# A change to a kernel

A Trainium2 kernel in Tile for eight cores. Each change is traced through the code before it is run; then its result is given, and at the end why.

## The inputs

From the reference program:

~~~python
kernel_name = 'mk_macaron_d1_jaxref_r8_591c04'
~~~

The reference program's inputs, by name, type and shape, before any split over the cores:

~~~text
L0_attn_x: bfloat16 [4, 512, 128]
L0_attn_Wa: bfloat16 [128, 16]
L0_attn_ba: bfloat16 [16]
L0_attn_We: bfloat16 [128, 16]
L0_attn_be: bfloat16 [16]
L0_attn_Wi: bfloat16 [128, 128]
L0_attn_Wo: bfloat16 [128, 128]
L0_attn_Wv: bfloat16 [128, 128]
L0_attn_Wout: bfloat16 [128, 128]
L0_attn_chi: bfloat16 [16]
L0_attn_beta_p: bfloat16 [16]
L0_attn_iv_p: bfloat16 [16]
L0_attn_ov_p: bfloat16 [16]
L0_ffn_gate_w: bfloat16 [128, 8]
L0_ffn_Wg: bfloat16 [8, 128, 256]
L0_ffn_Wu: bfloat16 [8, 128, 256]
L0_ffn_Wd: bfloat16 [8, 256, 128]
~~~

## The kernel

This version passes the check below.

~~~python
from contextlib import ExitStack
import ml_dtypes
import numpy as np
import concourse.bass as bass
import concourse.tile as tile
from concourse import mybir
from concourse.libnrt import (
    PhysicalAddress,
    get_dma_mask_from_physical,
    logical_to_physical_core_id,
    TRN2_NUM_CORES_PER_NODE as NODE,
)
BF = mybir.dt.bfloat16
F16 = mybir.dt.float16
F32 = mybir.dt.float32
ALU = mybir.AluOpType
AF = mybir.ActivationFunctionType
AX = mybir.AxisListType.X
N_ROUNDS = 5
STEP = [16.0 ** -(r + 1) for r in range(N_ROUNDS)]
SAFE = 64.0
def input_shard_spec():
    return {"L0_attn_x": (("core_a", "core_b"), None, None)}
def _consts():
    p = np.arange(128)
    j = p % 16
    c32 = np.zeros((128, 17), np.float32)
    c32[:, 0] = j * STEP[0]
    c32[p, 1 + p // 8] = 1.0
    c16 = np.zeros((128, 2, 128), np.float16)
    for i in p:
        c16[i, 0, i ^ 4] = -1.0 if i % 8 < 4 else 1.0
    c16[p, 1, p // 8] = 1.0
    cbf = np.zeros((128, 512 + 8 * N_ROUNDS), np.float32)
    for r in range(N_ROUNDS):
        for k in p[j > 0]:
            cbf[k, 512 + 8 * r + k // 16] = STEP[r]
        if r + 1 < N_ROUNDS:
            for k in p:
                for m in range(k - k % 16, k - k % 16 + 16):
                    first = -(m % 16) * STEP[1] if r == 0 else 15 * (m % 16) * STEP[r + 1]
                    cbf[k, 128 * r + m] = -STEP[r] if k % 16 else first
    return c32, c16, cbf.astype(ml_dtypes.bfloat16)
def kernel(tc, ins, outs):
    nc = tc.nc
    out = outs[0]
    V, S, T, G = nc.vector, nc.scalar, nc.tensor, nc.gpsimd
    ET = mybir.EngineType
    def route(arm, rank):
        node = arm.logical - arm.logical % 8
        pd = logical_to_physical_core_id((node + rank) % NODE, arm.node_id_4, trn_type="TRN2")
        pa = PhysicalAddress.from_phys(pd, node_id=arm.node_id_4)
        return pa, get_dma_mask_from_physical(arm.pa.phys, pd)
    def peer_send(cc, dst, src, sem):
        n = None
        for arm in tc.SwitchCoreId([ET.Pool], n=4 * NODE):
            pa, mask = route(arm, arm.logical % 8 ^ 1)
            k = bin(mask).count("1")
            assert n in (None, k)
            n = k
            cc.remote_dma(dst, src, remote_sem=sem, pid=pa.pnc, routing_id=pa.rid, dma_engine_mask=mask)
        cc.wait_inc(sem, n, acquire=[dst])
    c32_np, c16_np, cbf_np = _consts()
    c32_d = nc.inline_tensor(c32_np, name="c32")
    cbf_d = nc.inline_tensor(cbf_np, name="cbf")
    c16_d = nc.inline_tensor(c16_np, name="c16")
    with (
        tc.sbuf_pool(name="const", bufs=1) as cp,
        tc.sbuf_pool(name="work", bufs=1) as wp,
        tc.sbuf_pool(name="rot", bufs=3) as rp,
        tc.sbuf_pool(name="probs", bufs=8) as pp,
        tc.psum_pool(name="psB", bufs=1) as pB,
        tc.psum_pool(name="psM", bufs=2) as pM,
        ExitStack() as phase,
    ):
        wrm = cp.tile([128, 512], BF, name="wrm")
        V.memset(wrm[:], 0.0)
        xb = cp.tile([128, 4, 128], BF, name="xb")
        S.preload_act_table_set("natural_log_exp_and_others")
        onesb = cp.tile([128, 128], BF, name="onesb")
        G.memset(onesb[:], 1.0)
        idb = cp.tile([128, 128], BF, name="idb")
        G.affine_select(out=idb[:], in_=onesb[:], pattern=[[-1, 128]], compare_op=ALU.is_equal, fill=0.0,
                        base=0, channel_multiplier=1)
        id16 = cp.tile([128, 128], F16, name="id16")
        G.tensor_copy(id16[:], idb[:])
        id16 = id16[:]
        id32 = cp.tile([128, 128], F32, name="id32")
        G.tensor_copy(id32[:], idb[:])
        id32 = id32[:]
        for arm in tc.SwitchCoreId([ET.SP], n=4 * NODE):
            halves = ins["L0_attn_x"][0].rearrange("(h p c) d -> p h c d", h=2, c=2)
            if arm.logical % 2:
                halves = halves[:, ::-1]
            nc.sync.dma_start(out=xb[:].rearrange("p (h c) d -> p h c d", h=2), in_=halves)
        gwb = cp.tile([128, 8], BF, name="gwb")
        nc.sync.dma_start(out=gwb[:], in_=ins["L0_ffn_gate_w"][:, :])
        c32 = cp.tile([128, 17], F32, name="c32s")
        c16 = cp.tile([128, 2, 128], F16, name="c16s")
        cbf = cp.tile([128, 512 + 8 * N_ROUNDS], BF, name="cbfs")
        wg = cp.tile([128, 8, 256], BF, name="wg")
        wu = cp.tile([128, 8, 256], BF, name="wu")
        wd = cp.tile([128, 8, 2, 128], BF, name="wd")
        def load_experts(q):
            es = slice(4 * q, 4 * q + 4)
            nc.sync.dma_start(out=wg[:, es], in_=ins["L0_ffn_Wg"][es].rearrange("e d i -> d e i"))
            nc.sync.dma_start(out=wu[:, es], in_=ins["L0_ffn_Wu"][es].rearrange("e d i -> d e i"))
            nc.sync.dma_start(out=wd[:, es], in_=ins["L0_ffn_Wd"][es].rearrange("e (p h) d -> p e h d", h=2))
        load_experts(0)
        nc.scalar.dma_start(out=c32[:], in_=c32_d[:, :])
        nc.scalar.dma_start(out=c16[:], in_=c16_d[:, :, :])
        prm = cp.tile([128, 4], BF, name="prm")
        for i, nm in enumerate(["L0_attn_beta_p", "L0_attn_iv_p", "L0_attn_ov_p", "L0_attn_chi"]):
            src = ins[nm][:].unsqueeze(1).unsqueeze(2).to_broadcast([16, 8, 1])
            nc.sync.dma_start(out=prm[:, i : i + 1], in_=src)
        nc.sync.dma_start(out=cbf[:], in_=cbf_d[:, :])
        load_experts(1)
        wqk = cp.tile([128, 2, 128], BF, name="wqk")
        nc.sync.dma_start(out=wqk[:, 0], in_=ins["L0_attn_Wi"][:, :])
        nc.sync.dma_start(out=wqk[:, 1], in_=ins["L0_attn_Wo"][:, :])
        wv = cp.tile([128, 160], BF, name="wv")
        nc.sync.dma_start(out=wv[:, 0:128], in_=ins["L0_attn_Wv"][:, :])
        nc.sync.dma_start(out=wv[:, 128:144], in_=ins["L0_attn_We"][:, :])
        nc.sync.dma_start(out=wv[:, 144:160], in_=ins["L0_attn_Wa"][:, :])
        wo = cp.tile([128, 128], BF, name="wo")
        nc.sync.dma_start(out=wo[:], in_=ins["L0_attn_Wout"][:, :])
        bias = cp.tile([128, 32], BF, name="bias")
        nc.sync.dma_start(out=bias[:, 0:16], in_=ins["L0_attn_be"][:].unsqueeze(0).to_broadcast([128, 16]))
        nc.sync.dma_start(out=bias[:, 16:32], in_=ins["L0_attn_ba"][:].unsqueeze(0).to_broadcast([128, 16]))
        ones32 = cp.tile([16, 1], F32, name="ones32")
        G.memset(ones32[:], 1.0)
        cen = cp.tile([128, 2, 8], BF, name="cen")
        eps = cp.tile([128, 1], F32, name="eps")
        G.memset(eps[:], 1e-5)
        va = [wp.tile([128, 2, 16, 10], F16, name=f"va{i}") for i in range(2)]
        for i in range(2):
            G.memset(va[i][:, :, :, 9:10], 1.0)
        affo = wp.tile([128, 2, 8], F32, name="affo")
        xTo = wp.tile([128, 256], F16, name="xTo")
        gath = wp.tile([128, 8, 256], BF, name="gath")
        for q in range(4):
            V.memzero(gath[:, 2 * q : 2 * q + 2])
        with tc.collective(
            replica_groups=[list(range(8))],
            shared_outs=[affo[:], xTo[:], gath[:]],
            sems=5,
        ) as cc, tc.manual_schedule(engines={ET.PE, ET.Activation, ET.DVE, ET.Pool}):
            def warm(n, cols=256):
                if not n:
                    return
                wps = pB.tile([128, 512], F32, name="wps", tag="at")
                for _ in range(n):
                    T.matmul(wps[:, 0:cols], lhsT=wrm[:, 0:128], rhs=wrm[:, 0:cols], start=True, stop=True)
            def warm2(n, cols):
                wps = pM.tile([128, 512], F32, name="wps", tag="m")
                for _ in range(n):
                    T.matmul(wps[:, 0:cols], lhsT=wrm[:, 0:128], rhs=wrm[:, 0:cols], start=True, stop=True)
            warm(4, 512)
            def bf16_parts(x, nm):
                parts = [wp.tile([128, 2, 128], BF, name=f"part{i}" + nm) for i in range(2)]
                G.tensor_copy(parts[0][:], x[:])
                G.tensor_tensor(out=parts[1][:], in0=x[:], in1=parts[0][:], op=ALU.subtract)
                return parts
            def rstd(rs, mv):
                S.activation(out=rs, in_=mv, func=AF.Ln, bias=eps[:])
                S.activation(out=rs, in_=rs, func=AF.Exp, scale=-0.5)
            def ffn(pF, x, nt, nm, tail, pads, st=None, xt=None):
                full = nt == 4
                mv = wp.tile([128, nt, 2], F32, name="mv" + nm)
                rs = wp.tile([128, nt], F32, name="rs" + nm)
                n = nt // 2
                if full:
                    xt = wp.tile([128, nt, 128], BF, name="xt" + nm)
                    raws = [pool.tile([128, n, 128], BF, name="raw", tag=tag) for pool, tag in ((pM, "m"), (pB, "y"))]
                lg = pM.tile([128, 512], F32, name="m", tag="m")
                lgv = lg[:, 0 : 8 * nt].rearrange("p (t e) -> p t e", e=8)
                if full:
                    for g in range(2):
                        for t in range(n):
                            T.transpose(raws[g][:, t], x[:, n * g + t], idb[:])
                    st = wp.tile([128, nt, 6], F32, name="st" + nm)
                    for t in range(nt):
                        V.bn_stats(st[:, t], x[:, t])
                    for g in range(2):
                        S.copy(xt[:, n * g : n * g + n], raws[g][:])
                if full:
                    cps = pF.tile([128, 512], F32, name="cps", tag="gu0")
                    T.matmul(cps[:, 0:8], lhsT=onesb[:], rhs=gwb[:], start=True, stop=True)
                for t in range(n):
                    V.bn_aggr(mv[:, t], st[:, t])
                if full:
                    V.tensor_scalar(out=cen[:, 0], in0=cps[:, 0:8], scalar1=-1.0 / 128, scalar2=None, op0=ALU.mult)
                for t in range(n, nt):
                    V.bn_aggr(mv[:, t], st[:, t])
                if full:
                    V.scalar_tensor_tensor(out=cen[:, 1], in0=cps[:, 0:8], scalar=-1.0 / 128, in1=cen[:, 0],
                                           op0=ALU.mult, op1=ALU.subtract)
                warm(*pads[0])
                for t in range(nt):
                    for i, rhs in enumerate((gwb[:], cen[:, 0], cen[:, 1])):
                        T.matmul(lgv[:, t], lhsT=xt[:, t], rhs=rhs, start=(i == 0), stop=(i == 2))
                rstd(rs[:], mv[:, :, 1])
                warm(*pads[1])
                mx = wp.tile([128, nt], F32, name="mx" + nm)
                aff = wp.tile([128, nt, 8], F32, name="aff" + nm)
                rden = wp.tile([128, 4], F32, name="rden" + nm)
                z = wp.tile([128, nt, 8], F32, name="z" + nm)
                V.tensor_reduce(out=mx[:], in_=lgv, op=ALU.max, axis=AX)
                bc = lambda a: a.unsqueeze(2).to_broadcast([128, nt, 8])
                V.tensor_tensor(out=z[:], in0=lgv, in1=bc(mx[:]), op=ALU.subtract)
                if full:
                    V.tensor_tensor(out=z[:], in0=z[:], in1=bc(rs[:]), op=ALU.mult)
                    S.activation(out=aff[:], in_=z[:], func=AF.Exp)
                else:
                    for t in range(nt):
                        S.activation(out=aff[:, t], in_=z[:, t], func=AF.Exp, scale=rs[:, t : t + 1])
                    peer_send(cc, affo[:], aff[:], cc.sems[2])
                S.preload_act_table(AF.Silu)
                xn = wp.tile([128, 2, 128], F16, name="xn" + nm)
                xps = pM.tile([128, 2, 128], F16, name="m", tag="m")
                V.tensor_scalar(out=xn[:, 0], in0=x[:, 0], scalar1=mv[:, 0, 0:1], scalar2=rs[:, 0:1],
                                op0=ALU.subtract, op1=ALU.mult)
                T.transpose(xps[:, 0], xn[:, 0], id16)
                V.tensor_scalar(out=xn[:, 1], in0=x[:, 1], scalar1=mv[:, 1, 0:1], scalar2=rs[:, 1:2],
                                op0=ALU.subtract, op1=ALU.mult)
                T.transpose(xps[:, 1], xn[:, 1], id16)
                warm(*pads[2])
                x16 = wp.tile([128, 2, 128], F16, name="x16" + nm)
                rep = wp.tile([128, 4, 8, 16], F32, name="rep" + nm)
                def norm_rep(eng, src, q, n):
                    eng.tensor_tensor(out=rep[:, q : q + n], in0=src[:, :, 0:8].unsqueeze(3).to_broadcast([128, n, 8, 16]),
                                      in1=rden[:, q : q + n].unsqueeze(2).unsqueeze(3).to_broadcast([128, n, 8, 16]),
                                      op=ALU.mult)
                def norm(src, q, n):
                    if q:
                        V.tensor_copy(x16[:], xps[:])
                    V.tensor_reduce(out=rden[:, q : q + n], in_=src[:], op=ALU.add, axis=AX)
                    V.reciprocal(rden[:, q : q + n], rden[:, q : q + n])
                    if full:
                        V.tensor_copy(x16[:], xps[:])
                norm(aff, 0, nt)
                if full:
                    norm_rep(G, aff[:, 2:4], 2, 2)
                    norm_rep(V, aff[:, 0:2], 0, 2)
                else:
                    norm_rep(G, aff[:], 0, 2)
                    norm(affo, 2, 2)
                    norm_rep(V, affo[:], 2, 2)
                affn = wp.tile([128, 2, 8], F32, name="affn" + nm)
                affh = wp.tile([128, 2, 8], F32, name="affh" + nm)
                y = wp.tile([128, 2, 128, 4], F16, name="y" + nm)
                yw = [wp.tile([128, 2, 128, 2], F16, name=f"yw{q}" + nm) for q in range(2)]
                yw2 = wp.tile([128, 2, 2, 128], F16, name="yw2" + nm)
                yl = [wp.tile([128, 2, 128], F16, name=f"yl{q}" + nm) for q in range(2)]
                gus, yps, hs, sls = {}, {}, {}, {}
                def pe_gu(e, k):
                    if e > 7:
                        return
                    gus[e, k] = pF.tile([128, 2, 256], F32, name="gu", tag=f"gu{k}")
                    for hf in range(2):
                        T.matmul(gus[e, k][:, hf], lhsT=(wg, wu)[k][:, e, hf::2], rhs=x16[:].rearrange("p t n -> p (t n)"),
                                 start=True, stop=True)
                def silu(e):
                    if e > 7:
                        return
                    sls[e] = rp.tile([128, 2, 256], F16, name="sl")
                    S.activation(out=sls[e][:], in_=gus[e, 0][:], func=AF.Silu)
                def mul_h(e, q=slice(0, 2)):
                    if q.start == 0:
                        hs[e] = rp.tile([128, 2, 256], F16, name="h")
                    V.tensor_tensor(out=hs[e][:, q], in0=sls[e][:, q], in1=gus[e, 1][:, q], op=ALU.mult)
                def pe_y(e):
                    if e < 0:
                        return
                    if e % 2 == 0 or e == 7:
                        pool, tag = {0: (pB, "y"), 2: (pM, "m"), 4: (pB, "at"), 6: (pM, "m"), 7: (pF, "gu0")}[e]
                        yps[e] = pool.tile([128, 2, 2, 128], F32, name="yp", tag=tag)
                    yp = yps[e][:, 0] if e > 5 else yps[e - e % 2][:, e % 2]
                    for t in range(2):
                        for hf in range(2):
                            T.matmul(yp[:, t], lhsT=hs[e][:, hf, t * 128 : (t + 1) * 128], rhs=wd[:, e, hf],
                                     start=(hf == 0), stop=(hf == 1))
                def y_out(q, t):
                    S.copy(y[:, t, :, 2 * q : 2 * q + 2].rearrange("p d e -> p e d"), yps[2 * q][:, :, t])
                def y_weigh(eng, q, t):
                    eng.tensor_tensor(out=yw[q][:, t], in0=y[:, t, :, 2 * q : 2 * q + 2],
                                      in1=w16[:, t, 2 * q : 2 * q + 2].unsqueeze(1).to_broadcast([128, 128, 2]), op=ALU.mult)
                def y_scale(t, e):
                    S.activation(out=yw2[:, t, e - 4], in_=yps[4][:, e - 4, t], func=AF.Copy, scale=w[:, t, e : e + 1])
                def y_last(e):
                    V.tensor_tensor(out=yl[e - 6][:], in0=yps[e][:, 0],
                                    in1=w16[:, :, e : e + 1].to_broadcast([128, 2, 128]), op=ALU.mult)
                cnt = wp.tile([128, N_ROUNDS], F32, name="cnt" + nm)
                ind = wp.tile([128, N_ROUNDS], BF, name="ind" + nm)
                thr = wp.tile([128, N_ROUNDS], F32, name="thr" + nm)
                junk = [wp.tile([128, 512], BF, name=f"junk{i}" + nm) for i in range(2)]
                jt = pM.tile([128, 512], F32, name="m", tag="m")
                T.matmul(jt[:, 0:16], lhsT=wrm[:, 0:128], rhs=wrm[:, 0:16], start=True, stop=True)
                mthr, tb = jt[:, 0:1], jt[:, 8:16]
                def count(r):
                    if r == 0:
                        V.tensor_scalar(out=junk[0][:], in0=at[:], scalar1=c32[:, 0:1], scalar2=None, op0=ALU.is_ge, op1=ALU.add,
                                        accum_out=cnt[:, 0:1])
                    else:
                        S.activation(out=junk[1][:], in_=at[:], func=AF.Sign, bias=thr[:, r : r + 1], accum_out=cnt[:, r : r + 1])
                def update(r, mid=lambda: None):
                    V.tensor_scalar(out=ind[:, r : r + 1], in0=cnt[:, r : r + 1], scalar1=-257.0 if r else 127.5, scalar2=None,
                                    op0=ALU.is_ge)
                    if r + 1 < N_ROUNDS:
                        T.matmul(mthr, lhsT=cbf[:, 128 * r : 128 * r + 128], rhs=ind[:, r : r + 1], start=False, stop=True,
                                 skip_group_check=True)
                        mid()
                        V.tensor_copy(thr[:, r + 1 : r + 2], mthr)
                def sums(r):
                    T.matmul(tb, lhsT=ind[:, r : r + 1].to_broadcast([128, 128]), rhs=cbf[:, 512 + 8 * r : 520 + 8 * r],
                             start=False, stop=True, skip_group_check=True)
                w = wp.tile([128, 2, 8], F32, name="w" + nm)
                w16 = wp.tile([128, 2, 8], F16, name="w16" + nm)
                def weights():
                    V.tensor_tensor(out=w[:], in0=affn[:], in1=tb[:, 0:8].unsqueeze(1).to_broadcast([128, 2, 8]), op=ALU.is_ge)
                    G.tensor_tensor(out=w16[:], in0=w[:], in1=affh[:], op=ALU.mult)
                def step(k, mid=lambda: None):
                    e = k + 1
                    pe_gu(e + 2, 0)
                    pe_gu(e + 1, 1)
                    last = k == N_ROUNDS - 1
                    if last:
                        mul_h(e, slice(0, 1))
                        update(k)
                        sums(k)
                    pe_y(e - 1)
                    mid()
                    silu(e + 2)
                    mul_h(e, slice(1, 2) if last else slice(0, 1) if e == 1 else slice(0, 2))
                def aff_T(t):
                    T.transpose(at[:, t], rep[:, t].rearrange("p e j -> p (e j)"), id32)
                at = pB.tile([128, 4, 128], F32, name="at", tag="at")
                pe_gu(0, 0)
                for t in range(4):
                    aff_T(t)
                silu(0)
                pe_gu(1, 0)
                pe_gu(2, 0)
                pe_gu(0, 1)
                pe_gu(1, 1)
                count(0)
                V.tensor_tensor(out=affn[:], in0=aff[:, 0:2, 0:8], in1=rden[:, 0:2].unsqueeze(2).to_broadcast([128, 2, 8]),
                                op=ALU.mult)
                G.tensor_scalar(out=affh[:], in0=affn[:], scalar1=0.5, scalar2=0.0, op0=ALU.mult, op1=ALU.add)
                parts = [x] if full else bf16_parts(x, nm)
                silu(1)
                silu(2)
                tail(-1)
                acc = []
                def start_acc(t):
                    acc.append(pF.tile([128, 128], F32, name="acc", tag=f"gu{t}"))
                    for i, part in enumerate(parts):
                        T.matmul(acc[t][:], lhsT=idb[:], rhs=part[:, t], start=(i == 0), stop=False)
                for k in range(7):
                    if k < N_ROUNDS - 1:
                        update(k, lambda: mul_h(k, (slice(0, 1), slice(1, 2))[k]) if k < 2 else None)
                        count(k + 1)
                        if k == 0:
                            mul_h(0, slice(1, 2))
                    step(k, lambda: weights() if k == 5 else None)
                    if k < 2 and not full:
                        warm2(2 * k + 1, 256)
                    if k == N_ROUNDS - 2:
                        for r in range(k + 1):
                            sums(r)
                    if k == 2:
                        y_out(0, 0)
                    if k == 4:
                        y_out(0, 1)
                        y_out(1, 0)
                    if k == 5:
                        G.tensor_tensor(out=w[:], in0=w[:], in1=affh[:], op=ALU.mult)
                        y_weigh(G, 0, 0)
                        y_out(1, 1)
                        y_weigh(G, 0, 1)
                        start_acc(0)
                    if k == 6:
                        for t, e in ((0, 4), (1, 4), (0, 5), (1, 5)):
                            y_scale(t, e)
                    tail(k)
                tail(7)
                start_acc(1)
                y_last(6)
                pe_y(7)
                y_weigh(V, 1, 1)
                y_weigh(V, 1, 0)
                y_last(7)
                terms = ([(0, yw[0][:, 0, :, e]) for e in range(2)]
                         + [(0, yw2[:, 0, 0]), (1, yw2[:, 1, 0])]
                         + [(t, yl[0][:, t]) for t in range(2)]
                         + [(1, yw[1][:, 1, :, e]) for e in range(2)] + [(0, yw2[:, 0, 1])]
                         + [(1, yw[0][:, 1, :, e]) for e in range(2)]
                         + [(0, yw[1][:, 0, :, e]) for e in range(2)]
                         + [(1, yw2[:, 1, 1])]
                         + [(t, yl[1][:, t]) for t in range(2)])
                for i, (t, term) in enumerate(terms):
                    T.matmul(acc[t][:], lhsT=id16, rhs=term, start=False, stop=i >= len(terms) - 2)
                return acc
            sg = cp.tile([128, 4], F32, name="sgp")
            gain = cp.tile([128, 1], F32, name="gain")
            ang = cp.tile([128, 2], F32, name="ang")
            cs = cp.tile([128, 2], F32, name="cs")
            rot = cp.tile([128, 2, 128], F16, name="rotm")
            def side(k):
                if k == -1:
                    S.activation(out=sg[:, 0:3], in_=prm[:, 0:3], func=AF.Tanh, scale=0.5)
                    S.activation(out=sg[:, 3:4], in_=prm[:, 3:4], func=AF.Tanh)
                    G.tensor_scalar(out=ang[:, 0:1], in0=sg[:, 0:1], scalar1=-float(np.pi / 2), scalar2=0.0,
                                    op0=ALU.mult, op1=ALU.add)
                    G.tensor_scalar(out=ang[:, 1:2], in0=sg[:, 0:1], scalar1=float(np.pi / 2), scalar2=float(np.pi / 2),
                                    op0=ALU.mult, op1=ALU.add)
                if k == 0:
                    S.activation(out=cs[:], in_=ang[:], func=AF.Sin)
                    G.tensor_scalar(out=sg[:, 1:3], in0=sg[:, 1:3], scalar1=0.5, scalar2=0.5, op0=ALU.mult, op1=ALU.add)
                    G.tensor_mul(gain[:], sg[:, 1:2], sg[:, 2:3])
                    G.tensor_mul(gain[:], gain[:], sg[:, 3:4])
                if k == 1:
                    G.tensor_scalar(out=cs[:], in0=cs[:], scalar1=gain[:], scalar2=0.0, op0=ALU.mult, op1=ALU.add)
                if k in (2, 3):
                    q = k - 2
                    G.tensor_scalar(out=rot[:, q], in0=(c16[:, 0], id16)[q], scalar1=cs[:, 1 - q : 2 - q], scalar2=0.0,
                                    op0=ALU.mult, op1=ALU.add)
                if k == 7:
                    G.tensor_tensor(out=rot[:, 0], in0=rot[:, 0], in1=rot[:, 1], op=ALU.add)
                if k == 7:
                    S.preload_act_table_set("natural_log_exp_and_others")
            pF = phase.enter_context(tc.psum_pool(name="psF", bufs=2))
            acc = ffn(pF, xb, 4, "f1", side, ((3, 256), (6, 256), (0, 256)))
            x1 = wp.tile([128, 2, 128], F32, name="x1")
            st = wp.tile([128, 2, 6], F32, name="sta")
            mv = wp.tile([128, 2, 2], F32, name="mva")
            rs = wp.tile([128, 2], F32, name="rsa")
            xn = wp.tile([128, 2, 128], F16, name="xna")
            xTt = wp.tile([128, 2, 128], F16, name="xTt")
            xT = xTt[:].rearrange("p t n -> p (t n)")
            for t in range(2):
                V.bn_stats(st[:, t], acc[t][:])
            for t in range(2):
                V.bn_aggr(mv[:, t], st[:, t])
            for func, src in ((AF.Ln, mv[:, :, 1]), (AF.Exp, rs[:])):
                for t in range(2):
                    S.activation(out=rs[:, t : t + 1], in_=src[:, t : t + 1], func=func,
                                 **(dict(bias=eps[:]) if func == AF.Ln else dict(scale=-0.5)))
            warm(7, 512)
            xps = [pool.tile([128, 128], F16, name="xps", tag=tag) for pool, tag in ((pM, "m"), (pB, "y"))]
            for t in range(2):
                V.tensor_scalar(out=xn[:, t], in0=acc[t][:], scalar1=mv[:, t, 0:1], scalar2=rs[:, t : t + 1],
                                op0=ALU.subtract, op1=ALU.mult)
                T.transpose(xps[t][:], xn[:, t], id16)
                if t == 0:
                    S.copy(x1[:, 1], acc[1][:])
            S.copy(x1[:, 0], acc[0][:])
            S.copy(xTt[:, 0], xps[0][:])
            V.tensor_copy(xTt[:, 1], xps[1][:])
            phase.close()
            pA = phase.enter_context(tc.psum_pool(name="psA", bufs=2))
            peer_send(cc, xTo[:], xT, cc.sems[1])
            q16 = wp.tile([128, 256], F16, name="q16")
            qm = wp.tile([128, 16, 256], F16, name="qm")
            kT = wp.tile([128, 2, 256], F16, name="kT")
            heads = c16[:, 1, 0:16]
            apr = wp.tile([128, 2, 16], F32, name="apr")
            def project(pool, tag, which, src):
                n = src.shape[1]
                ps = pool.tile([128, n], F32, name="qk", tag=tag)
                T.matmul(ps[:], lhsT=wqk[:, which], rhs=src, start=True, stop=True)
                return ps
            def mask_pair(src, t):
                V.tensor_tensor(out=qm[:, 0:2, 128 * t : 128 * t + 128], in0=src[:].unsqueeze(1).to_broadcast([128, 2, 128]),
                                in1=heads[:, 0:2].unsqueeze(2).to_broadcast([128, 2, 128]), op=ALU.mult)
            def mask_heads(eng, h0, h1):
                for h in range(h0, h1):
                    eng.tensor_scalar(out=qm[:, h], in0=q16[:], scalar1=c32[:, 1 + h : 2 + h], scalar2=0.0,
                                      op0=ALU.mult, op1=ALU.add)
            pvs, ezs = {}, {}
            def values_mm(i, src):
                n = 160 if i == 0 else 144
                ps = (pB, pM)[i].tile([128, 512], F32, name="pv", tag=("at", "m")[i])
                pvs[i] = pv = ps[:, 0 : 2 * n].rearrange("p (t n) -> p t n", n=n)
                for t in range(2):
                    T.matmul(pv[:, t], lhsT=src[:, t * 128 : (t + 1) * 128], rhs=wv[:, 0:n], start=True, stop=True)
                ezs[i] = ez = wp.tile([128, 2, n - 128], F32, name=f"ez{i}")
                V.tensor_tensor(out=ez[:], in0=pv[:, :, 128:n],
                                in1=bias[:, 0 : n - 128].unsqueeze(1).to_broadcast([128, 2, n - 128]), op=ALU.add)
            def values_gate(i):
                S.activation(out=ezs[i][:], in_=ezs[i][:], func=AF.Exp, scale=-1.0)
            def values_out(i):
                ez, pv = ezs[i], pvs[i]
                V.tensor_scalar(out=ez[:], in0=ez[:], scalar1=1.0, scalar2=None, op0=ALU.add)
                ex = wp.tile([128, 2, 16], F32, name=f"ex{i}")
                V.reciprocal(ex[:], ez[:, :, 0:16])
                for t in range(2):
                    V.tensor_tensor(out=va[i][:, t, :, 0:8],
                                    in0=pv[:, t, 0:128].rearrange("p (h d) -> p h d", d=8),
                                    in1=ex[:, t].unsqueeze(2).to_broadcast([128, 16, 8]), op=ALU.mult)
                (V, G)[i].tensor_copy(va[i][:, :, :, 8], ex[:])
                if i == 0:
                    G.tensor_scalar(out=apr[:], in0=ez[:, :, 16:32], scalar1=1e-8, scalar2=0.0, op0=ALU.mult, op1=ALU.add)
            qps = []
            for t, banks in enumerate((((pB, "at"), (pM, "m")), ((pM, "m"), (pB, "y")))):
                qps.append(project(*banks[0], 0, xTt[:, t]))
                kp = project(*banks[1], 1, xTt[:, t])
                mask_pair(qps[t], t)
                S.copy(kT[:, 0, 128 * t : 128 * t + 128], kp[:])
            S.copy(q16[:], project(pA, "a", 0, xT)[:])
            mask_heads(V, 2, 4)
            mask_heads(G, 8, 16)
            av = pB.tile([128, 2, 16, 16], F32, name="av", tag="y")
            units = [(i, pr) for i in range(2) for pr in range(8)]
            sps = {}
            def scores(u):
                i, pr = units[u]
                if u == 0:
                    sps[u] = [pM.tile([128, 2, 2, 128], F32, name="a0", tag="m"), pA.tile([128, 2, 2, 128], F32, name="a", tag="a")]
                    for t in range(2):
                        for kt in range(2):
                            T.matmul(sps[u][t][:, kt], lhsT=kT[:, i, kt * 128 : (kt + 1) * 128],
                                     rhs=qm[:, 0:2, 128 * t : 128 * t + 128], start=True, stop=True)
                    return
                sps[u] = sp = pA.tile([128, 2, 2, 256], F32, name="a", tag="a")
                for kt in range(2):
                    T.matmul(sp[:, kt], lhsT=kT[:, i, kt * 128 : (kt + 1) * 128],
                             rhs=qm[:, 2 * pr : 2 * pr + 2].rearrange("p h n -> p (h n)"), start=True, stop=True)
            def attend(u):
                i, pr = units[u]
                pe = pp.tile([128, 2, 2, 256], BF, name="pe")
                for t, sp in enumerate(sps[u] if u == 0 else [sps[u]]):
                    S.activation(out=pe[:, :, :, 128 * t : 128 * t + 128] if u == 0 else pe[:], in_=sp[:], func=AF.Exp,
                                 scale=float(1.0 / np.sqrt(8.0)))
                return pe
            def weigh(u, pe):
                i, pr = units[u]
                for z in range(2):
                    hd = 2 * pr + z
                    for kt in range(2):
                        for qt in range(2):
                            T.matmul(av[:, qt, hd, 0:10], lhsT=pe[:, kt, z, qt * 128 : (qt + 1) * 128],
                                     rhs=va[i][:, kt, hd], start=(u == 0 and z == kt == qt == 0), stop=True,
                                     skip_group_check=True)
            sq = wp.tile([128, 3, 256], F16, name="sq")
            nmx = wp.tile([128, 3, 16], F32, name="nmx")
            nm = wp.tile([16, 2], F32, name="nm")
            bad = wp.tile([16, 2], F32, name="bad")
            badb = wp.tile([16, 1], BF, name="badb")
            badi = wp.tile([1, 1], mybir.dt.int32, name="badi")
            def squares(k, src):
                V.tensor_tensor(out=sq[:, k], in0=src, in1=src, op=ALU.mult)
            def norms():
                ps = pM.tile([128, 512], F32, name="m", tag="m")
                nv = ps[:, 0:96].rearrange("p (k t h) -> p k t h", k=3, t=2)
                for k in range(3):
                    for t in range(2):
                        T.matmul(nv[:, k, t], lhsT=sq[:, k, t * 128 : (t + 1) * 128], rhs=heads, start=True, stop=True)
                V.tensor_reduce(out=nmx[:], in_=nv.rearrange("p k t h -> p k h t"), op=ALU.max, axis=AX)
            def range_flag(k):
                if k == 0:
                    V.tensor_tensor(out=nmx[:, 1], in0=nmx[:, 1], in1=nmx[:, 2], op=ALU.max)
                ps = pM.tile([128, 512], F32, name="m", tag="m")
                T.transpose(ps[0:16, 0:128], nmx[:, k], id32)
                V.tensor_reduce(out=nm[:, k : k + 1], in_=ps[0:16, 0:128], op=ALU.max, axis=AX)
            def range_flag2():
                V.tensor_tensor(out=bad[:, 0:1], in0=nm[:, 0:1], in1=nm[:, 1:2], op=ALU.mult)
                V.tensor_scalar(out=bad[:, 1:2], in0=bad[:, 0:1], scalar1=8.0 * SAFE * SAFE, scalar2=None, op0=ALU.is_le)
                V.tensor_scalar(out=badb[:], in0=bad[:, 1:2], scalar1=-1.0, scalar2=1.0, op0=ALU.mult, op1=ALU.add)
            def range_flag3():
                ps = pM.tile([128, 512], F32, name="m", tag="m")
                T.matmul(ps[0:1, 0:1], lhsT=badb[:], rhs=onesb[0:16, 0:1], start=True, stop=True)
                V.tensor_scalar(out=badi[:], in0=ps[0:1, 0:1], scalar1=0.0, scalar2=None, op0=ALU.is_gt)
            def attend_with_max(av):
                sc = float(1.0 / np.sqrt(8.0))
                av5 = av[:].rearrange("p t (g r) c -> p t g r c", r=4)
                va5 = [v[:].rearrange("p t (g r) c -> p t g r c", r=4) for v in va]
                vg = wp.tile([128, 4, 4, 10], F16, name="vg")
                qg = wp.tile([128, 4, 256], F16, name="qg")
                qm4 = qm[:].rearrange("p (g r) n -> p g r n", r=4)
                with tc.For_i(0, 4, 1) as g:
                    one = bass.ds(g, 1)
                    for i in range(2):
                        for kt in range(2):
                            V.tensor_copy(vg[:, 2 * i + kt].unsqueeze(1), va5[i][:, kt, one])
                    V.tensor_copy(qg[:].unsqueeze(1), qm4[:, one])
                    sums = pM.tile([128, 2, 4, 16], F32, name="m3", tag="m")
                    for r in range(4):
                        for qt in range(2):
                            sp = pB.tile([128, 512], F32, name="s2", tag="at")
                            T.matmul(sp[:], lhsT=qg[:, r, qt * 128 : (qt + 1) * 128], rhs=kT[:].rearrange("p i n -> p (i n)"),
                                     start=True, stop=True)
                            mx = rp.tile([128, 1], F32, name="mx")
                            V.tensor_reduce(out=mx[:], in_=sp[:], op=ALU.max, axis=AX, negate=True)
                            V.tensor_scalar(out=mx[:], in0=mx[:], scalar1=sc, scalar2=None, op0=ALU.mult)
                            pq = rp.tile([128, 4, 128], F16, name="pq")
                            S.activation(out=pq[:].rearrange("p k n -> p (k n)"), in_=sp[:], func=AF.Exp, scale=sc, bias=mx[:])
                            tp = pM.tile([128, 4, 128], F16, name="m2", tag="m")
                            for k in range(4):
                                T.transpose(tp[:, k], pq[:, k], id16)
                            pk = rp.tile([128, 4, 128], F16, name="pk")
                            V.tensor_copy(pk[:], tp[:])
                            for k in range(4):
                                T.matmul(sums[:, qt, r, 0:10], lhsT=pk[:, k], rhs=vg[:, k, r],
                                         start=(r == qt == k == 0), stop=True, skip_group_check=True)
                    for qt in range(2):
                        V.tensor_copy(av5[:, qt, one, :, 0:10], sums[:, qt, :, 0:10].unsqueeze(1))
            def fold_wout():
                wop = pM.tile([128, 512], F32, name="m", tag="m")
                T.matmul(wop[:, 0:128], lhsT=rot[:, 0], rhs=wo[:], start=True, stop=True)
                V.tensor_copy(woutp[:], wop[:, 0:128])
            dn = wp.tile([128, 2, 16], F32, name="dn")
            o = wp.tile([128, 2, 16, 8], F16, name="o")
            def finish(av, h0, h1):
                d = dn[:, :, h0:h1]
                V.tensor_tensor(out=d, in0=apr[:, :, h0:h1], in1=av[:, :, h0:h1, 9], op=ALU.mult)
                V.tensor_tensor(out=d, in0=d, in1=av[:, :, h0:h1, 8], op=ALU.add)
                V.reciprocal(d, d)
                V.tensor_tensor(out=o[:, :, h0:h1], in0=av[:, :, h0:h1, 0:8],
                                in1=d.unsqueeze(3).to_broadcast([128, 2, h1 - h0, 8]), op=ALU.mult)
            woutp = cp.tile([128, 128], F16, name="woutp")
            scores(0)
            values_mm(0, xT)
            mask_heads(V, 4, 6)
            scores(1)
            pes = {}
            done = 0
            for u in range(16):
                pes[u] = attend(u)
                if u >= 12:
                    weigh(u - 1, pes[u - 1])
                    done = u
                if u < 14:
                    scores(u + 2)
                if u == 0:
                    mask_heads(V, 6, 8)
                    values_gate(0)
                while u >= 3 and done < u and done < 2 * u - 5:
                    weigh(done, pes[done])
                    done += 1
                if u == 1:
                    values_out(0)
                if u == 2:
                    kp = project(pM, "m", 1, xTo[:])
                    V.tensor_copy(kT[:, 1], kp[:])
                if u == 3:
                    x1_parts = bf16_parts(x1, "x1")
                    values_mm(1, xTo)
                    for k, src in enumerate((q16[:], kT[:, 0], kT[:, 1])):
                        squares(k, src)
                if u == 5:
                    values_gate(1)
                    values_out(1)
                if u == 6:
                    norms()
                if u in (7, 8):
                    range_flag(u - 7)
                if u == 9:
                    range_flag2()
                    fold_wout()
                if u == 10:
                    range_flag3()
                if u in (12, 14):
                    h0, h1 = ((0, 8), (8, 12))[u // 2 - 6]
                    avs = wp.tile([128, 2, 16, 10], F32, name=f"avs{u}")
                    V.tensor_copy(avs[:, :, h0:h1], av[:, :, h0:h1, 0:10])
                    finish(avs, h0, h1)
                if u == 14:
                    warm(2, 512)
                if u == 13:
                    flag = nc.values_load(badi[:], min_val=0, max_val=1)
            weigh(15, pes[15])
            ao = [pA.tile([128, 128], F32, name="ao", tag="a") for t in range(2)]
            for t in range(2):
                for i, part in enumerate(x1_parts):
                    T.matmul(ao[t][:], lhsT=idb[:], rhs=part[:, t], start=(i == 0), stop=False)
            warm(2, 512)
            finish(av, 12, 16)
            with tc.If(flag > 0, preferred_fallthrough_block=True):
                attend_with_max(av)
                finish(av, 0, 16)
            oT = wp.tile([128, 256], F16, name="oT")
            x2 = wp.tile([128, 2, 128], F32, name="x2")
            oTp = [pool.tile([128, 128], F16, name="oTp", tag=tag) for pool, tag in ((pM, "m"), (pB, "at"))]
            x2T = pB.tile([128, 2, 128], F32, name="x2T", tag="y")
            for t in range(2):
                T.transpose(oTp[t][:], o[:, t].rearrange("p h d -> p (h d)"), id16)
            for t in range(2):
                for i, part in enumerate(x1_parts):
                    T.matmul(x2T[:, t], lhsT=part[:, t], rhs=idb[:], start=(i == t == 0), stop=False, skip_group_check=True)
            for t in range(2):
                cols = slice(t * 128, (t + 1) * 128)
                (S.copy, V.tensor_copy)[t](oT[:, cols], oTp[t][:])
            T.matmul(ao[0][:], lhsT=oT[:, 0:128], rhs=woutp[:], start=False, stop=True)
            T.matmul(x2T[:], lhsT=woutp[:], rhs=oT[:], start=False, stop=True, skip_group_check=True)
            T.matmul(ao[1][:], lhsT=oT[:, 128:256], rhs=woutp[:], start=False, stop=True)
            warm(4, 256)
            st2 = wp.tile([128, 2, 6], F32, name="stf2")
            xt2 = wp.tile([128, 2, 128], F16, name="xtf2")
            S.copy(xt2[:], x2T[:])
            for t in range(2):
                V.bn_stats(st2[:, t], ao[t][:])
                S.copy(x2[:, t], ao[t][:])
            phase.close()
            pF = phase.enter_context(tc.psum_pool(name="psF2", bufs=2))
            acc = ffn(pF, x2, 2, "f2", lambda k: None, ((0, 256), (9, 256), (4, 256)), st2, xt2)
            xf = gath[:, 0]
            V.tensor_copy(xf[:, 0:128], acc[0][:])
            S.copy(xf[:, 128:256], acc[1][:])
            n_eng = 8
            for arm in tc.SwitchCoreId([ET.Pool], n=4 * NODE):
                me = arm.logical % 8
                if me == 0:
                    cc.wait_inc(cc.sems[3], 3 * n_eng, acquire=[gath[:, 1:4]])
                    cc.wait_inc(cc.sems[4], 4 * n_eng, acquire=[gath[:, 4:8]])
                else:
                    pa, mask = route(arm, 0)
                    eng = [i for i in range(16) if mask >> i & 1][:n_eng]
                    assert len(eng) == n_eng
                    cc.remote_dma(gath[:, me], xf, remote_sem=cc.sems[3 + me // 4], pid=pa.pnc, routing_id=pa.rid,
                                  dma_engine_mask=sum(1 << i for i in eng))
        for q, eng in ((0, nc.sync), (1, nc.scalar)):
            eng.dma_start(
                out=out[2 * q : 2 * q + 2].rearrange("b (h p c) d -> p (b h) (c d)", h=2, c=2),
                in_=gath[:, 4 * q : 4 * q + 4],
            )
~~~

## The check

Each version is built for the chip and then run in the instruction-level simulator with its race detector on. The run must end, and the outputs must be finite and agree with the reference within bounds. A version can fail by a data race, a semaphore race, a deadlock, NaN or inf, wrong values, a read of memory that it has not written, or a refusal by the build. The simulator fills memory that was never written with NaN and refuses most reads of bytes that still belong to an earlier tile. Tile gives a tile its slot at its first write; tiles of one tag take their slots in the order in which the code first writes them, while other ready work may be reordered; a deadlock over slots is found when the kernel is built.

## Change 1, to the kernel above

~~~diff
--- before.py
+++ after.py
@@ -363,8 +363,8 @@
                         if k == 0:
                             mul_h(0, slice(1, 2))
                     step(k, lambda: weights() if k == 5 else None)
-                    if k < 2 and not full:
-                        warm2(2 * k + 1, 256)
+                    if k in (1, 2) and not full:
+                        warm2(2, 256)
                     if k == N_ROUNDS - 2:
                         for r in range(k + 1):
                             sums(r)
~~~

### Trace

1. The one hunk alters the filler call in the `for k in range(7)` loop of `ffn`, only for `not full` (the second call, "f2", nt=2). Before: `warm2(2 * k + 1, 256)` at k=0 (1 matmul) and k=1 (3 matmuls). After: `warm2(2, 256)` at k=1 and k=2. It touches pool `pM`, tag "m", `bufs=2`, one bank per tile, and TensorE's order. No semaphore, shape or index elsewhere changes.

2. Operands: `T.matmul(wps[:, 0:cols], lhsT=wrm[:, 0:128], rhs=wrm[:, 0:cols], start=True, stop=True)`. `wrm` is [128,512] bf16, set by `V.memset(wrm[:], 0.0)`. Columns 0:256 of a 512-column fp32 tile fit one bank. This is legal, and `wps` is never read, so no value depends on it.

3. Does dropping the k=0 filler remove a wait that something needs? It wrote only its own bank, and its slot was next used by the k=1 filler. No reader loses a producer, so this closes.

4. The tag "m" tiles of f2, in order of first write: `lg`; `xps` ("m"); `jt`, first written by `T.matmul(jt[:, 0:16], ...)`; then the fillers and the `yps` tiles from `pe_y`. The dictionary `{0: (pB, "y"), 2: (pM, "m"), 4: (pB, "at"), 6: (pM, "m"), 7: (pF, "gu0")}` gives "m" to e=2 and e=6.

5. Life of each. `lg` ends at the `z` subtraction, and `xps` ends at `V.tensor_copy(x16[:], xps[:])` inside `norm(affo, 2, 2)`. `jt` carries `mthr` (column 0) and `tb` (columns 8:16). `mthr` is written in `update(r)` for r=0..3. `tb` is written by `sums(0..3)` at k=3 and `sums(4)` in `step(4)`, and read by `weights()` in `step(5)`. So `jt` holds one slot until k=5.

6. When does `yps[2]` start? `step(k)` sets `e = k + 1` and calls `pe_y(e - 1)`, which is `pe_y(k)`. `yps[2]` is therefore first written in `step(2)`. `pe_y(3)` writes its other half in `step(3)`: `yps[e - e % 2][:, e % 2]`. Its reads are `y_out(1, 0)` at k=4 and `y_out(1, 1)` at k=5. It holds the second slot until k=5.

7. The passing order by hand. k=0: `jt` plus filler, two slots. k=1: the first filler has no reader and is free once its matmul is done, so the second filler takes that slot. k=2: `yps[2]` takes it after that. k=6: `yps[6]` finds both `jt` and `yps[2]` released in k=5. Never more than two are live.

8. The changed order. k=0: `jt` only. k=1: after `step(1)` the filler takes the other slot; two matmuls, no reader, then free. k=2: `step(2)` runs `pe_y(2)`, and `yps[2]` takes that slot. After `step(2)`, `warm2(2, 256)` asks for a third "m" tile while `jt` and `yps[2]` hold both slots.

9. Can either slot be released before that filler's first matmul? `jt` needs `weights()`, which needs `sums(4)`, a TensorE instruction of `step(4)`. Its threshold matmul of `update(3)` also comes later. `yps[2]` needs `y_out(1, 1)`, and `pe_y(3)` in `step(3)` still has to write it. All of these are TensorE work written after the k=2 filler.

10. Could TensorE take those later matmuls ahead of the filler? The block is under `tc.manual_schedule(engines={ET.PE, ET.Activation, ET.DVE, ET.Pool})`, which lists PE, so its instructions keep the written order. The Trainium skill's TensorE page likewise says matmuls start and complete in program order, with only weight loads pulled ahead. The filler waits for a release that lies behind it in its own queue: a cycle.

11. Would the first `ffn` call escape? It has `full` true, so no filler runs there; the cycle arises in f2, which every core builds. `warm` under tag "at" and the other pools are unchanged.

12. Weighing: operands and values close, and the slot cycle of steps 8 to 10 holds on every schedule with TensorE in written order. It should be found when slots are assigned at build time, before any run. The forecast is a deadlock over the two "m" slots at the k=2 filler in f2.

Verdict before the run: it deadlocks (chance of passing: 4 in 100).

### Result

The version deadlocked.

~~~text
concourse.bass_interp.DeadlockException: Deadlock detected!
Tile wps_2782 (needed by I-2783, InstMatmult from kernel.py::157) is waiting for a slot of tag 'm' of pool 'psM' (bufs=2); all of that tag's slots are held by m_2682, yp_2773.
If the tiles on a line above must be live at the same time, raise bufs= for their tag or give some of them another tag.
Core 0, ins I-2784, InstMatmult from kernel.py::157 deadlocked waiting for instruction I-2783, InstMatmult from kernel.py::157 to start in instruction I-2784
Core 0, ins I-2787, InstMatmult from kernel.py::310 deadlocked waiting for instruction I-2784, InstMatmult from kernel.py::157 to start in instruction I-2787
Core 0, ins I-2788, InstTensorCopy from kernel.py::313 deadlocked waiting for instruction I-2787, InstMatmult from kernel.py::310 to complete in instruction I-2788
Core 0, ins I-2789, InstActivation from kernel.py::305 deadlocked waiting for instruction I-2788, InstTensorCopy from kernel.py::313 to complete in instruction I-2789
Core 0, ins I-2791, InstMatmult from kernel.py::261 deadlocked waiting for instruction I-2787, InstMatmult from kernel.py::310 to start in instruction I-2791
Core 0, ins I-2792, InstMatmult from kernel.py::261 deadlocked waiting for instruction I-2791, InstMatmult from kernel.py::261 to start in instruction I-2792
Core 0, ins I-2794, InstMatmult from kernel.py::261 deadlocked waiting for instruction I-2792, InstMatmult from kernel.py::261 to start in instruction I-2794
Core 0, ins I-2796, InstMatmult from kernel.py::281 deadlocked waiting for instruction I-2795, InstMatmult from kernel.py::261 to start in instruction I-2796
Core 0, ins I-2797, InstMatmult from kernel.py::281 deadlocked waiting for instruction I-2796, InstMatmult from /
~~~

## Trying a fix

Steps 8 to 10 found it: `wps_2782`, needed by I-2783, is the k=2 filler; `m_2682` is `jt` and `yp_2773` is `yps[2]`, holding both "m" slots. The repair must write that filler before `pe_y(2)` takes the slot; PSUM has no spare bank for `bufs=3`.

~~~diff
--- before.py
+++ after.py
@@ -363,6 +363,8 @@
                         if k == 0:
                             mul_h(0, slice(1, 2))
+                    if k == 2 and not full:
+                        warm2(2, 256)
                     step(k, lambda: weights() if k == 5 else None)
-                    if k in (1, 2) and not full:
+                    if k == 1 and not full:
                         warm2(2, 256)
                     if k == N_ROUNDS - 2:
~~~

Both fillers now lie between `step(1)` and `step(2)`, when `jt` holds one "m" slot and the other is free. The k=2 filler waits only for the k=1 filler's earlier matmuls, and `yps[2]` then waits only for the filler. Neither release lies later in TensorE's order. Two matmuls at each of k=1 and k=2 remain. The bank count and all read values stay unchanged; a hidden second fault is unlikely. Chance of passing: 96 in 100.

The patched version passed the check.

The run confirms that with the k=2 filler ahead of `step(2)` the check passes; the patched version was not run on a chip. The patch cures the fault for the check and keeps two matmuls at each of k=1 and k=2. It gives up the filler's place behind `step(2)`. "The repair must write that filler before `pe_y(2)`" is too strong: after `step(2)`, tag "gu0" would offer the slot that `silu(4)`, written in `step(1)`, releases. No run tested that.

## Why change 1 failed

The deciding rule is that a tag with `bufs=2` gives a third tile no slot until a holder's last use is done, and that this use must not depend on work queued behind the waiting instruction on its own engine. It comes from the pool's `bufs=2`, the `manual_schedule` that names PE, and the message. Before the change, f2 wrote no filler between the first write of `yps[2]` and the reads at k=5, so no third live "m" tile arose.

On a chip. The build stops while the instructions are being ordered, so no program exists and nothing reaches a chip.

The trace in hindsight. The forecast was right. Steps 8 to 10 decided it: the k=2 filler as third tile, both holders alive, and TensorE in written order. These hold. One sentence of step 9 is too broad: "All of these are TensorE work" does not fit `weights()`, which runs on VectorE and GpSimd, or `y_out(1, 1)`, a ScalarE copy. The TensorE work is `sums(4)`, the threshold matmul of `update(3)` and `pe_y(3)`; the two releasing reads depend on `sums(4)` and `pe_y(3)`, so the cycle stands. The message settles the question in step 10, whether later matmuls could pass the filler: I-2787 waits on I-2784 to start. Step 10 took the meaning of `manual_schedule` from its name and argument, a reading that the message's chain supports. The run of the patched version named no second fault.

To carry over. When an instruction that first writes a pool tile is moved, count the tiles of that tag live at the new place against `bufs=`. If they fill the slots, check that at least one holder can be released without that instruction and without work queued behind it, or behind an instruction that depends on it, on an engine whose instructions keep the written order.
